# A change to a kernel

A Trainium2 kernel in raw Bass. Each change is traced through the code before it is run; then its result is given, and at the end why.

## The inputs

From the reference program:

~~~python
kernel_name = 'mk_macaron_d1_jaxref_r8_867f2d'
_drawn_inputs = setup_inputs
def setup_inputs(seed: int=0):
    np.random.seed(seed)
    _w = jnp.asarray
    def _L0_attn_setup():
        import jax, jax.numpy as jnp
        import numpy as np
        B, L, D = (2, 256, 128)
        H, HD = (16, 64)
        LD = 32
        key = jax.random.key(seed)
        ks = jax.random.split(key, 6)
        s = lambda fan_in: 1.0 / np.sqrt(fan_in)
        x_bld = jax.random.normal(ks[0], (B, L, D), dtype=jnp.float32)
        Wq = jax.random.normal(ks[1], (D, H, HD), dtype=jnp.float32) * s(D)
        Wkv_down = jax.random.normal(ks[2], (D, LD), dtype=jnp.float32) * s(D)
        Wk_up = jax.random.normal(ks[3], (LD, H, HD), dtype=jnp.float32) * s(LD)
        Wv_up = jax.random.normal(ks[4], (LD, H, HD), dtype=jnp.float32) * s(LD)
        Wout = jax.random.normal(ks[5], (H, HD, D), dtype=jnp.float32) * s(H * HD)
        return {'x_bld': x_bld, 'Wq': Wq, 'Wkv_down': Wkv_down, 'Wk_up': Wk_up, 'Wv_up': Wv_up, 'Wout': Wout}
    _L0_attn_in = _L0_attn_setup()
    def _L0_ffn_setup():
        import jax, jax.numpy as jnp
        import numpy as np
        INT4_QMAX = 7.0
        def simulate_quantize_int4(w):
            scale = jnp.max(jnp.abs(w)) / INT4_QMAX
            q = jnp.clip(jnp.round(w / scale), -8.0, 7.0)
            return q * scale
        key = jax.random.key(seed)
        k_x, k_w, k_bias, k_a, k_b = jax.random.split(key, 5)
        d_in, features, rank = (128, 128, 16)
        x = jax.random.normal(k_x, (4, 1024, d_in), dtype=jnp.float32)
        kernel = jax.random.normal(k_w, (d_in, features), dtype=jnp.float32)
        bias = jax.random.normal(k_bias, (features,), dtype=jnp.float32)
        a = jax.random.normal(k_a, (d_in, rank), dtype=jnp.float32) * (1.0 / np.sqrt(d_in))
        b = jax.random.normal(k_b, (rank, features), dtype=jnp.float32) * 0.01
        return {'x': x, 'kernel': kernel, 'bias': bias, 'a': a, 'b': b}
    _L0_ffn_in = _L0_ffn_setup()
    _d = {'L0_attn_x_bld': _L0_attn_in['x_bld'], 'L0_attn_Wq': _L0_attn_in['Wq'], 'L0_attn_Wkv_down': _L0_attn_in['Wkv_down'], 'L0_attn_Wk_up': _L0_attn_in['Wk_up'], 'L0_attn_Wv_up': _L0_attn_in['Wv_up'], 'L0_attn_Wout': _L0_attn_in['Wout'], 'L0_ffn_kernel': _L0_ffn_in['kernel'], 'L0_ffn_bias': _L0_ffn_in['bias'], 'L0_ffn_a': _L0_ffn_in['a'], 'L0_ffn_b': _L0_ffn_in['b']}
    _x0 = _d['L0_attn_x_bld']
    _d['L0_attn_x_bld'] = jax.random.normal(jax.random.fold_in(jax.random.key(seed), 1), (16, 512, 128), dtype=_x0.dtype)
    del _x0
    return _d
def setup_inputs(seed=0):
    import zlib
    import numpy as np
    out = dict(_drawn_inputs(seed))
    spreads = {}
    factors = {'L0_ffn_a': 8.0, 'L0_ffn_b': 8.0}
    for name, (base, spread) in spreads.items():
        noise = np.random.default_rng([zlib.crc32(name.encode()), seed]).standard_normal(out[name].shape)
        drawn = base * np.exp(spread * noise) if base else spread * noise
        out[name] = jnp.asarray(drawn.astype(out[name].dtype))
    for name, factor in factors.items():
        out[name] = (out[name] * factor).astype(out[name].dtype)
    return out
~~~

## The kernel

This version passes the check below. Parts that the changes do not touch are left out, as marked.

~~~python
from contextlib import ExitStack
import concourse.bass as bass
from concourse import mybir
F32 = mybir.dt.float32
F32R = mybir.dt.float32r
ALU = mybir.AluOpType
ACT = mybir.ActivationFunctionType
AX = mybir.AxisListType
P = 128
B, L, D = 16, 512, 128
H, HD, LD = 16, 64, 32
RANK = 16
TT = L // P
HG = P // LD
G = H // HG
EPS = 1e-5
QMAX = 7.0
MASKED = -3.0e38
ROUND = 1.5 * 2.0 ** 23
KS = 3 * LD
KM = KS + 1
F_UNITS = 9
HALF = H // 2
RING = 3
MAX_TILES = HALF * TT
A_DELAY = 6
A_ORDER = ([(0, i) for i in range(MAX_TILES)] + [(1, i) for i in range(A_DELAY)] + [(0, None)]
           + [(1, i) for i in range(A_DELAY, MAX_TILES)] + [(1, None)])
A_UNITS = len(A_ORDER)
A_TURNS = A_UNITS // RING
MAX_T = [A_ORDER.index((half, None)) for half in range(2)]
T_UNITS = 3
STEPS = G * TT
SCORES = STEPS * HG
DMA = 16
Q_DMAS = 3 * HG
def wait_batch(eng, sem, t, off, per, k):
    if isinstance(t, int):
        if t * per + off * per + k > 0:
            eng.wait_ge(sem, t * per + off * per + k)
    else:
        eng.wait_ge(sem, t * per + (off * per + k))
def nth(par):
    return DMA // 2, DMA - DMA // 2 * par
def units_of(s):
    first, n = 2, STEPS - 2
    return [] if s < first else list(range((s - first) * (A_UNITS - 1) // n, (s - first + 1) * (A_UNITS - 1) // n))
FRONT_AT = {1: 0, 2: 1, 4: 2, 5: 3, 6: 4, 7: 5, 8: 6, 9: 7, 10: 8}
TAIL_AT = {3: 0, 5: 1, 6: 2}
def macaron_block(nc, x, wq, wkv_down, wk_up, wv_up, wout, ffn_w, ffn_bias, ffn_a, ffn_b, out):
    ctx = ExitStack()
    with ctx:
        def sb(name, shape, dt=F32):
            return ctx.enter_context(nc.sbuf_tensor(name, shape, dt))
        def sem(name):
            return ctx.enter_context(nc.semaphore(name))
# ... lines 57 to 84 left out
        x1_back = sb("x1_back", [P, TT, D])
        x2 = sb("x2", [P, TT, D])
        x2b = sb("x2b", [P, TT, D])
        x3 = sb("x3", [P, TT, D])
# ... lines 89 to 92 left out
        t_stats = sb("t_stats", [P, TT, 6])
        t_mv = sb("t_mv", [P, TT, 2])
        t_var = sb("t_var", [P, TT])
        t_rstd = sb("t_rstd", [P, TT])
        xn = sb("xn", [P, TT, D])
        xn_t = sb("xn_t", [P, L])
        xn3 = sb("xn3", [P, TT, D])
        xn3_t = sb("xn3_t", [P, L])
        q_high = sb("q_high", [P, G, L], F32R)
        q_low = sb("q_low", [P, G, L], F32R)
        lat_staged = sb("lat_staged", [P, TT, LD])
# ... lines 104 to 106 left out
        lat = [sb(f"lat{i}", [P, TT, LD]) for i in range(2)]
        maxima = sb("maxima", [P, H * TT])
        max_t = [sb(f"max_t{i}", [HALF * TT, P], F32R) for i in range(2)]
        probs = [sb(f"probs{i}", [P, HG, L]) for i in range(2)]
        den = sb("den", [P, L])
        den_inv = sb("den_inv", [P, L])
        den_spread = sb("den_spread", [P, G, L])
        y_sb = sb("y_sb", [P, G, L])
        banks = [ctx.enter_context(nc.psum_tensor(f"bank{i}", [P, L], F32)) for i in range(8)]
        ring, (aux, score0, score1, y_bank, den_bank) = banks[:RING], banks[RING:]
        scores = [score0, score1]
        w_loaded = sem("w_loaded")
# ... lines 119 to 129 left out
        f_full = sem("f_full")
        f_free = sem("f_free")
        qh_made = sem("qh_made")
        kh_made = sem("kh_made")
        x1_saved = [sem("x1_saved0"), sem("x1_saved1")]
        x1_loaded = sem("x1_loaded")
        q_stacked = [sem("q_stacked0"), sem("q_stacked1")]
        keys_landed = sem("keys_landed")
        lat_landed = sem("lat_landed")
# ... lines 139 to 142 left out
        exp_done = sem("exp_done")
        p_ready = sem("p_ready")
        pv_done = sem("pv_done")
        y_free = sem("y_free")
        den_free = sem("den_free")
        den_made = sem("den_made")
        y_normed = sem("y_normed")
        t_dve = sem("t_dve")
        t_moments = sem("t_moments")
        t_pool = sem("t_pool")
        t_rstd_made = sem("t_rstd_made")
        x2b_made = sem("x2b_made")
        t_normed = sem("t_normed")
        t_full = sem("t_full")
        t_free = sem("t_free")
        out_stored = sem("out_stored")
        waits_passed = sem("waits_passed")
        def wait_batch_alone(eng, sem, t, off, per, k):
            wait_batch(eng, sem, t, off, per, k)
            eng.sem_inc(waits_passed, 1)
        def stages(t):
            known = isinstance(t, int)
            return [not known or 0 <= t + off < B for off in (0, 1, 2, -1)]
        LOOP_FROM, LOOP_TO = 2, B - 4
        def rounds(eng, one_round):
            for t in range(-2, LOOP_FROM):
                one_round(t, t % 2)
            with eng.Fori(LOOP_FROM, LOOP_TO, 2) as t:
                one_round(t, 0)
                one_round(t + 1, 1)
            for t in range(LOOP_TO, B + 1):
                one_round(t, t % 2)
        block = ctx.enter_context(nc.Block())
        @block.sync
        def _(sp):
# ... lines 178 to 188 left out
            def one_round(t, par):
                attend, top, prep, end = stages(t)
                def place_max(half):
                    wait_batch_alone(sp, a_free[MAX_T[half] % RING], t, 1 - half, A_TURNS, MAX_T[half] // RING + 1)
                    dst = q_stack[(1 + half + par) % 2][KS:KM, half * HALF:(half + 1) * HALF, :]
                    sp.dma_start(dst.rearrange("o h (i q) -> o (h i) q", q=P).bitcast(F32),
                                 max_t[half][:].bitcast(F32)).then_inc(max_landed[half], DMA)
                if attend:
                    place_max(1)
                if end:
                    wait_batch_alone(sp, x1_saved[1 - par], t, -1, *nth(1 - par))
                    wait_batch_alone(sp, t_free, t, -2, T_UNITS, 1)
                    sp.dma_start(x1_back[:], out_tiles[t - 1]).then_inc(x1_loaded, DMA)
                if not isinstance(t, int) or t + 3 < B:
                    wait_batch_alone(sp, f_normed, t, 1, 2, 1)
                    wait_batch_alone(sp, xb_made, t, 1, 1, 1)
                    sp.dma_start(x_in[:, 1 - par], x_tiles[t + 3]).then_inc(x_loaded[1 - par], DMA)
# ... lines 206 to 224 left out
                if prep:
                    wait_batch_alone(sp, f_free, t, 2, F_UNITS, 8)
                    wait_batch_alone(sp, s_full, t, 0, SCORES, SCORES)
                    sp.dma_start(keys[par][0:KS, :].bitcast(F32), keys_staged[:].bitcast(F32)).then_inc(keys_landed, DMA)
                    stack_queries(1)
                    wait_batch_alone(sp, f_free, t, 2, F_UNITS, 9)
                    wait_batch_alone(sp, pv_done, t, 0, STEPS, STEPS)
                    sp.dma_start(lat[par][:], lat_staged[:]).then_inc(lat_landed, DMA)
            rounds(sp, one_round)
            sp.wait_ge(out_stored, DMA * B)
            for saved in x1_saved:
                sp.wait_ge(saved, DMA * B // 2)
        @block.gpsimd
        def _(pool):
# ... lines 239 to 252 left out
            def one_round(t, par):
                attend, top, prep, end = stages(t)
                def rstd(moments, per, k, off, mv, var, out_, chain, done):
                    wait_batch_alone(pool, moments, t, off, per, k)
                    nc.gpsimd.tensor_scalar(var, mv, EPS, None, ALU.add).then_inc(chain, 1)
                    wait_batch(pool, chain, t, off, per, k)
                    nc.gpsimd.tensor_tensor(out_, var, neg_half[:], ALU.pow).then_inc(done, 1)
                for s in range(STEPS):
                    if prep and s == 0:
                        wait_batch(pool, x_loaded[par], t, 2, *nth(par))
                        wait_batch(pool, f_free, t, 1, F_UNITS, 2)
                        nc.gpsimd.tensor_tensor(xb[:], x_in[:, par], half_bias[:, None, :].broadcast_to([P, TT, D]),
                                                ALU.add).then_inc(xb_made, 1)
                        rstd(f_moments, 2, 1, 2, f_mv[:, 0, :, 1], f_var[:, 0], f_rstd[:, 0], f_pool, f_rstd_made)
                    if attend:
                        n = min(P, L)
                        wait_batch_alone(pool, exp_done, t, 0, SCORES, HG * (s + 1))
                        diag = probs[s % 2][:, :, 0:n]
                        nc.gpsimd.affine_select(out=diag, in_=diag, compare_op=ALU.is_ge, fill=0.0, base=0,
                                                pattern=[[0, HG], [1, n]], channel_multiplier=-1).then_inc(p_ready, 1)
                    if end and s == 3:
                        rstd(t_moments, 1, 1, -1, t_mv[:, :, 1], t_var[:], t_rstd[:], t_pool, t_rstd_made)
                    if prep and s == 2:
                        rstd(f_moments, 2, 2, 2, f_mv[:, 1, :, 1], f_var[:, 1], f_rstd[:, 1], f_pool, f_rstd_made)
                    if end and s == 4:
                        wait_batch(pool, t_free, t, -1, T_UNITS, 1)
                        nc.gpsimd.tensor_tensor(x2b[:], x2[:], half_bias[:, None, :].broadcast_to([P, TT, D]),
                                                ALU.add).then_inc(x2b_made, 1)
            rounds(pool, one_round)
        @block.scalar
        def _(act):
            def one_round(t, par):
                attend, top, prep, end = stages(t)
                def read_max(half):
                    v = MAX_T[half]
                    wait_batch(act, a_full, t, 1 - half, A_UNITS, v + 1)
                    wait_batch(act, max_landed[half], t, 1 - half, DMA, 0)
                    nc.scalar.activation(max_t[half][:], ring[v % RING][0:MAX_TILES, 0:P], ACT.Copy,
                                         scale=-1.0).then_inc(a_free[v % RING], 1)
                def exp(s, e):
                    n = L - P * (s % TT)
                    u = HG * s + e
                    wait_batch(act, s_full, t, 0, SCORES, u + 1)
                    if e == 0:
                        wait_batch(act, pv_done, t, 0, STEPS, s - 1)
                    nc.scalar.activation(probs[s % 2][:, e, 0:n], scores[u % 2][:, 0:n], ACT.Exp).then_inc(exp_done, 1)
                def read_y(g):
                    wait_batch(act, pv_done, t, 0, STEPS, TT * (g + 1))
                    if g == 0:
                        wait_batch(act, t_full, t, -1, T_UNITS, 1)
                    nc.scalar.activation(y_sb[:, g, :], y_bank[:], ACT.Copy).then_inc(y_free, 1)
                if attend:
                    read_max(1)
                for s in range(STEPS):
                    if attend:
                        exp(s, 0)
                        exp(s, 1)
                    if top and MAX_T[0] in units_of(s):
                        read_max(0)
                    if attend:
                        exp(s, 2)
                        exp(s, 3)
                        if s and s % TT == 0:
                            read_y(s // TT - 1)
                    if end and s == 5:
                        wait_batch(act, t_full, t, -1, T_UNITS, 2)
                        nc.scalar.activation(xn3_t[:], aux[:], ACT.Copy).then_inc(t_free, 1)
                    if prep:
                        if s in (1, 4):
                            wait_batch(act, f_full, t, 2, F_UNITS, 1 if s == 1 else 3)
                            nc.scalar.activation(xn_t[:], aux[:], ACT.Copy).then_inc(f_free, 1)
                        if 5 <= s < 5 + G:
                            g = s - 5
                            wait_batch(act, f_full, t, 2, F_UNITS, 4 + g)
                            wait_batch(act, q_stacked[g // 2], t, 2, Q_DMAS * DMA, 0)
                            nc.scalar.activation(q_high[:, g, :], aux[:], ACT.Copy).then_inc(qh_made, 1)
                        if s == 9:
                            wait_batch(act, f_full, t, 2, F_UNITS, 8)
                            wait_batch(act, keys_landed, t, 2, DMA, 0)
                            nc.scalar.activation(keys_staged[:], aux[0:KS, :], ACT.Copy).then_inc(kh_made, 1)
                        if s == 10:
                            wait_batch(act, f_full, t, 2, F_UNITS, 9)
                            wait_batch(act, lat_landed, t, 2, DMA, 0)
                            nc.scalar.activation(lat_staged[:].rearrange("p i c -> p (i c)"), aux[:, 0:TT * LD],
                                                 ACT.Copy).then_inc(f_free, 1)
                if attend:
                    read_y(G - 1)
                    nc.scalar.activation(den[:], den_bank[:], ACT.Copy).then_inc(den_free, 1)
            rounds(act, one_round)
        @block.tensor
        def _(pe):
            pe.wait_ge(w_loaded, 11 * DMA)
            pe.wait_ge(const_made, 9 + G)
            for j in range(H // 2):
                nc.tensor.transpose(ring[j // 4][:, (j % 4) * P:(j % 4 + 1) * P], wq_in[:, j * P:(j + 1) * P], identity[:])
# ... lines 348 to 365 left out
            def one_round(t, par):
                attend, top, prep, end = stages(t)
                def score(s, e):
                    g, j = divmod(s, TT)
                    u = HG * s + e
                    if e == 0 and j == 0 and g % 2 == 0:
                        wait_batch(pe, max_landed[g // 2], t, 0, DMA, DMA)
                    wait_batch(pe, exp_done, t, 0, SCORES, u - 1)
                    nc.tensor.matmul(scores[u % 2][:, 0:L - P * j], keys[par][:, j * P:(j + 1) * P],
                                     q_stack[par][:, g * HG + e, j * P:L], start=True, stop=True).then_inc(s_full, 1)
                def weigh_latents(s):
                    g, j = divmod(s, TT)
                    wait_batch(pe, p_ready, t, 0, STEPS, s + 1)
                    if s == 0:
                        wait_batch(pe, lat_landed, t, 0, DMA, DMA)
                    if j == 0:
                        wait_batch(pe, y_free, t, 0, G, g)
                    for e in range(HG):
                        nc.tensor.matmul(y_bank[e * LD:(e + 1) * LD, j * P:L], lat[par][:, j, :],
                                         probs[s % 2][:, e, 0:L - P * j], start=(j == 0), stop=(j == TT - 1))
                def weigh_ones(s):
                    g, j = divmod(s, TT)
                    if s == 0:
                        wait_batch(pe, den_free, t, 0, 1, 0)
                    for e in range(HG):
                        last = nc.tensor.matmul(den_bank[e * LD:(e + 1) * LD, j * P:L], group_ones[:, g, :],
                                                probs[s % 2][:, e, 0:L - P * j], start=(s == 0), stop=(s == STEPS - 1))
                    last.then_inc(pv_done, 1)
                def max_unit(v):
                    half, i = A_ORDER[v]
                    off, bank = 1, ring[v % RING]
                    if v == MAX_T[1]:
                        off = 0
                    wait_batch(pe, a_free[v % RING], t, off, A_TURNS, v // RING)
                    if i is None:
                        for w in (v - 1, v - 2):
                            wait_batch(pe, a_free[w % RING], t, off, A_TURNS, w // RING + 1)
                        nc.tensor.transpose(bank[0:MAX_TILES, 0:P], maxima[:, half * MAX_TILES:(half + 1) * MAX_TILES],
                                            identity[:]).then_inc(a_full, 1)
                        return
                    if i == 0:
                        wait_batch(pe, q_stacked[half], t, 1, Q_DMAS * DMA, Q_DMAS * DMA)
                        if half == 0:
                            wait_batch(pe, keys_landed, t, 1, DMA, DMA)
                    h, j = half * HALF + i // TT, i % TT
                    nc.tensor.matmul(bank[:, 0:P * (j + 1)], q_stack[1 - par][0:KS, h, j * P:(j + 1) * P],
                                     keys[1 - par][0:KS, 0:P * (j + 1)], start=True, stop=True).then_inc(a_full, 1)
                def front_unit(u):
                    wait_batch(pe, f_free, t, 2, F_UNITS, u)
                    if end and u in (2, 3, 4):
                        wait_batch(pe, t_free, t, -1, T_UNITS, u - 1)
                    if u in (0, 2):
                        wait_batch(pe, f_normed, t, 2, 2, 1 + u // 2)
                        for i in range(TT):
                            last = nc.tensor.transpose(aux[:, i * P:(i + 1) * P], xn[:, i, :], identity[:])
                    elif u == 1:
                        for i in range(TT):
                            last = nc.tensor.matmul(aux[:, i * D:(i + 1) * D], xn_t[:, i * P:(i + 1) * P], w_ffn[:],
                                                    start=True, stop=True)
                    elif u < 7:
                        w = w_query[:, 2 * (u - 3):2 * (u - 2)].rearrange("p j e c -> p (j e c)")
                        last = nc.tensor.matmul(aux[:], w, xn_t[:], start=True, stop=True)
                    elif u == 7:
                        last = nc.tensor.matmul(aux[0:KS, :], wkv3[:].rearrange("p r c -> p (r c)"), xn_t[:],
                                                start=True, stop=True)
                    else:
                        for i in range(TT):
                            last = nc.tensor.matmul(aux[:, i * LD:(i + 1) * LD], xn_t[:, i * P:(i + 1) * P],
                                                    wkv3[:, 0, :], start=True, stop=True)
                    last.then_inc(f_full, 1)
                def tail_unit(u):
                    wait_batch(pe, t_free, t, -1, T_UNITS, u)
                    if prep:
                        wait_batch(pe, f_free, t, 2, F_UNITS, u + 2)
                    elif u == 0:
                        pe.wait_ge(f_free, F_UNITS * B)
                    if u == 0:
                        wait_batch(pe, y_normed, t, -1, 1, 1)
                        for i in range(TT):
                            for g in range(G):
                                last = nc.tensor.matmul(aux[:, i * D:(i + 1) * D], y_sb[:, g, i * P:(i + 1) * P],
                                                        w_out[:, g, :], start=(g == 0), stop=(g == G - 1))
                    elif u == 1:
                        wait_batch(pe, t_normed, t, -1, 1, 1)
                        for i in range(TT):
                            last = nc.tensor.transpose(aux[:, i * P:(i + 1) * P], xn3[:, i, :], identity[:])
                    else:
                        for i in range(TT):
                            last = nc.tensor.matmul(aux[:, i * D:(i + 1) * D], xn3_t[:, i * P:(i + 1) * P], w_ffn[:],
                                                    start=True, stop=True)
                    last.then_inc(t_full, 1)
                if attend:
                    max_unit(MAX_T[1])
                for s in range(STEPS):
                    tiles = units_of(s) if top else []
                    if attend:
                        score(s, 0)
                        score(s, 1)
                    for v in tiles[:2]:
                        max_unit(v)
                    if attend:
                        score(s, 2)
                        if s:
                            weigh_latents(s - 1)
                    for v in tiles[2:4]:
                        max_unit(v)
                    if attend:
                        score(s, 3)
                        if s:
                            weigh_ones(s - 1)
                    for v in tiles[4:]:
                        max_unit(v)
                    if end and s in TAIL_AT:
                        tail_unit(TAIL_AT[s])
                    if prep and s in FRONT_AT:
                        front_unit(FRONT_AT[s])
                if attend:
                    weigh_latents(STEPS - 1)
                    weigh_ones(STEPS - 1)
            rounds(pe, one_round)
        @block.vector
        def _(dve):
            nc.vector.memset(keys[0][KS:KM, :].bitcast(F32), 1.0).then_inc(const_made, 1)
            nc.vector.memset(keys[1][KS:KM, :].bitcast(F32), 1.0).then_inc(const_made, 1)
            dve.wait_ge(w_loaded, 11 * DMA)
            nc.vector.tensor_scalar(half_bias[:], half_bias[:], 0.5, None, ALU.mult).then_inc(w_dve, 1)
# ... lines 492 to 500 left out
            def link(ins):
                chain[0] += 1
                ins.then_inc(w_chain, 1)
                dve.wait_ge(w_chain, chain[0])
# ... lines 505 to 521 left out
            def one_round(t, par):
                attend, top, prep, end = stages(t)
                def moments(src, stats, mv, chain, per, k, off, done):
                    for i in range(TT):
                        last = nc.vector.bn_stats(stats[:, i, :], src[:, i, :])
                    last.then_inc(chain, 1)
                    wait_batch_alone(dve, chain, t, off, per, k)
                    for i in range(TT):
                        last = nc.vector.bn_aggr(mv[:, i, :], stats[:, i, :])
                    last.then_inc(done, 1)
                def normalise(dst, src, mv, rstd):
                    for i in range(TT):
                        last = nc.vector.tensor_scalar(dst[:, i, :], src[:, i, :], mv[:, i, 0:1], rstd[:, i:i + 1],
                                                       ALU.subtract, ALU.mult)
                    return last
                def max_unit(v):
                    half, i = A_ORDER[v]
                    if i is None:
                        return
                    h, j = half * HALF + i // TT, i % TT
                    n = P * (j + 1)
                    wait_batch_alone(dve, a_full, t, 1, A_UNITS, v + 1)
                    bank = ring[v % RING][:, 0:n]
                    nc.vector.tensor_tensor_reduce(out=bank, in0=bank, in1=corner[:, L - n:],
                                                   scale=1.0, scalar=MASKED, op0=ALU.add, op1=ALU.max,
                                                   accum_out=maxima[:, h * TT + j:h * TT + j + 1]).then_inc(a_free[v % RING], 1)
                def normalise_y():
                    wait_batch(dve, den_free, t, -1, 1, 1)
                    nc.vector.reciprocal(den_inv[:], den[:]).then_inc(den_made, 1)
                    wait_batch_alone(dve, den_made, t, -1, 2, 1)
                    for g in range(G):
                        last = nc.vector.stream_shuffle(den_spread[:, g, :], den_inv[:], [g] * LD)
                    last.then_inc(den_made, 1)
                    wait_batch(dve, den_made, t, -1, 2, 2)
                    nc.vector.tensor_tensor(y_sb[:], y_sb[:], den_spread[:], ALU.mult).then_inc(y_normed, 1)
                for s in range(STEPS):
                    if top:
                        for v in units_of(s):
                            max_unit(v)
                    if end and s == 0:
                        normalise_y()
                    if end and s == 3:
                        wait_batch(dve, t_full, t, -1, T_UNITS, 1)
                        wait_batch(dve, x1_loaded, t, -1, DMA, DMA)
                        nc.vector.tensor_tensor(x2[:].rearrange("p i d -> p (i d)"), aux[:],
                                                x1_back[:].rearrange("p i d -> p (i d)"), ALU.add).then_inc(t_free, 1)
                        wait_batch(dve, t_free, t, -1, T_UNITS, 1)
                        moments(x2, t_stats, t_mv, t_dve, 1, 1, -1, t_moments)
                    if end and s == 5:
                        wait_batch(dve, t_rstd_made, t, -1, 1, 1)
                        normalise(xn3, x2, t_mv, t_rstd).then_inc(t_normed, 1)
                    if end and s == 6:
                        wait_batch(dve, t_full, t, -1, T_UNITS, 3)
                        wait_batch(dve, x2b_made, t, -1, 1, 1)
                        wait_batch(dve, out_stored, t, -1, DMA, 0)
                        nc.vector.tensor_tensor(x3[:].rearrange("p i d -> p (i d)"), aux[:],
                                                x2b[:].rearrange("p i d -> p (i d)"), ALU.add).then_inc(t_free, 1)
                    if prep:
                        if s == 0:
                            wait_batch(dve, x_loaded[par], t, 2, *nth(par))
                            moments(x_in[:, par], f_stats[:, 0], f_mv[:, 0], f_dve, 2, 1, 2, f_moments)
                        if s == 1:
                            wait_batch(dve, f_rstd_made, t, 2, 2, 1)
                            wait_batch(dve, f_full, t, 1, F_UNITS, 3)
                            normalise(xn, x_in[:, par], f_mv[:, 0], f_rstd[:, 0]).then_inc(f_normed, 1)
                        if s == 2:
                            wait_batch(dve, f_full, t, 2, F_UNITS, 2)
                            wait_batch(dve, xb_made, t, 2, 1, 1)
                            wait_batch(dve, x1_saved[par], t, 0, *nth(par))
                            nc.vector.tensor_tensor(x1[:, par].rearrange("p i d -> p (i d)"), aux[:],
                                                    xb[:].rearrange("p i d -> p (i d)"), ALU.add).then_inc(f_free, 1)
                            wait_batch(dve, f_free, t, 2, F_UNITS, 2)
                            moments(x1[:, par], f_stats[:, 1], f_mv[:, 1], f_dve, 2, 2, 2, f_moments)
                        if s == 4:
                            wait_batch(dve, f_rstd_made, t, 2, 2, 2)
                            normalise(xn, x1[:, par], f_mv[:, 1], f_rstd[:, 1]).then_inc(f_normed, 1)
                        if 5 <= s < 5 + G:
                            g = s - 5
                            wait_batch(dve, qh_made, t, 2, G, g + 1)
                            nc.vector.tensor_tensor(q_low[:, g, :], aux[:], q_high[:, g, :].bitcast(F32),
                                                    ALU.subtract).then_inc(f_free, 1)
                        if s == 9:
                            wait_batch(dve, kh_made, t, 2, 1, 1)
                            low = keys_staged[LD:2 * LD, :]
                            nc.vector.tensor_tensor(low, aux[LD:2 * LD, :], low.bitcast(F32),
                                                    ALU.subtract).then_inc(f_free, 1)
            rounds(dve, one_round)
_INS = ['L0_attn_x_bld', 'L0_attn_Wq', 'L0_attn_Wkv_down', 'L0_attn_Wk_up', 'L0_attn_Wv_up', 'L0_attn_Wout',
        'L0_ffn_kernel', 'L0_ffn_bias', 'L0_ffn_a', 'L0_ffn_b']
_OUTS = [((16, 512, 128), 'float32')]
def kernel(**inputs):
# ... lines 613 to 618 left out
    for name in _INS:
        a = _np.ascontiguousarray(inputs[name])
        arrays[f"in_{name}_dram"] = a
        args.append(nc.dram_tensor(f"in_{name}_dram", a.shape, _mybir.dt.from_np(a.dtype), kind="ExternalInput").ap())
    for i, (shape, dtype) in enumerate(_OUTS):
        dt = _mybir.dt.from_np(_np.dtype(dtype))
        args.append(nc.dram_tensor(f"out_{i}_dram", shape, dt, kind="ExternalOutput").ap())
# ... lines 626 to 630 left out
~~~

## The check

Each version is built for the chip and then run in the instruction-level simulator with its race detector on. The run must end, and the outputs must be finite and agree with the reference within bounds. A version can fail by a data race, a semaphore race, a deadlock, NaN or inf, wrong values, a read of memory that it has not written, or a refusal by the build. The simulator fills memory that was never written with NaN and refuses most reads of bytes that still belong to an earlier tile.

## Change 1, to the kernel above

~~~diff
--- before.py
+++ after.py
@@ -45,8 +45,10 @@
 def units_of(s):
     first, n = 2, STEPS - 2
     return [] if s < first else list(range((s - first) * (A_UNITS - 1) // n, (s - first + 1) * (A_UNITS - 1) // n))
-FRONT_AT = {1: 0, 2: 1, 4: 2, 5: 3, 6: 4, 7: 5, 8: 6, 9: 7, 10: 8}
-TAIL_AT = {3: 0, 5: 1, 6: 2}
+FRONT_AT = [2, 3, 5, 7, 8, 10, 12, 13, 14]
+TAIL_AT = [6, 9, 11]
+LAG = 2
+BUFS = 4
 def macaron_block(nc, x, wq, wkv_down, wk_up, wv_up, wout, ffn_w, ffn_bias, ffn_a, ffn_b, out):
     ctx = ExitStack()
     with ctx:
@@ -107,11 +109,11 @@
         lat = [sb(f"lat{i}", [P, TT, LD]) for i in range(2)]
         maxima = sb("maxima", [P, H * TT])
         max_t = [sb(f"max_t{i}", [HALF * TT, P], F32R) for i in range(2)]
-        probs = [sb(f"probs{i}", [P, HG, L]) for i in range(2)]
+        probs = [sb(f"probs{i}", [P, HG, L]) for i in range(BUFS)]
         den = sb("den", [P, L])
         den_inv = sb("den_inv", [P, L])
-        den_spread = sb("den_spread", [P, G, L])
         y_sb = sb("y_sb", [P, G, L])
+        y_norm = sb("y_norm", [P, G, L])
         banks = [ctx.enter_context(nc.psum_tensor(f"bank{i}", [P, L], F32)) for i in range(8)]
         ring, (aux, score0, score1, y_bank, den_bank) = banks[:RING], banks[RING:]
         scores = [score0, score1]
@@ -195,6 +197,10 @@
                                  max_t[half][:].bitcast(F32)).then_inc(max_landed[half], DMA)
                 if attend:
                     place_max(1)
+                if top:
+                    wait_batch_alone(sp, f_free, t, 1, F_UNITS, 9)
+                    wait_batch_alone(sp, pv_done, t, -1, STEPS, STEPS)
+                    sp.dma_start(lat[1 - par][:], lat_staged[:]).then_inc(lat_landed, DMA)
                 if end:
                     wait_batch_alone(sp, x1_saved[1 - par], t, -1, *nth(1 - par))
                     wait_batch_alone(sp, t_free, t, -2, T_UNITS, 1)
@@ -227,9 +233,6 @@
                     wait_batch_alone(sp, s_full, t, 0, SCORES, SCORES)
                     sp.dma_start(keys[par][0:KS, :].bitcast(F32), keys_staged[:].bitcast(F32)).then_inc(keys_landed, DMA)
                     stack_queries(1)
-                    wait_batch_alone(sp, f_free, t, 2, F_UNITS, 9)
-                    wait_batch_alone(sp, pv_done, t, 0, STEPS, STEPS)
-                    sp.dma_start(lat[par][:], lat_staged[:]).then_inc(lat_landed, DMA)
             rounds(sp, one_round)
             sp.wait_ge(out_stored, DMA * B)
             for saved in x1_saved:
@@ -267,14 +270,14 @@
                     if attend:
                         n = min(P, L)
                         wait_batch_alone(pool, exp_done, t, 0, SCORES, HG * (s + 1))
-                        diag = probs[s % 2][:, :, 0:n]
+                        diag = probs[s % BUFS][:, :, 0:n]
                         nc.gpsimd.affine_select(out=diag, in_=diag, compare_op=ALU.is_ge, fill=0.0, base=0,
                                                 pattern=[[0, HG], [1, n]], channel_multiplier=-1).then_inc(p_ready, 1)
-                    if end and s == 3:
+                    if end and s == 7:
                         rstd(t_moments, 1, 1, -1, t_mv[:, :, 1], t_var[:], t_rstd[:], t_pool, t_rstd_made)
-                    if prep and s == 2:
+                    if prep and s == 4:
                         rstd(f_moments, 2, 2, 2, f_mv[:, 1, :, 1], f_var[:, 1], f_rstd[:, 1], f_pool, f_rstd_made)
-                    if end and s == 4:
+                    if end and s == 8:
                         wait_batch(pool, t_free, t, -1, T_UNITS, 1)
                         nc.gpsimd.tensor_tensor(x2b[:], x2[:], half_bias[:, None, :].broadcast_to([P, TT, D]),
                                                 ALU.add).then_inc(x2b_made, 1)
@@ -294,50 +297,48 @@
                     u = HG * s + e
                     wait_batch(act, s_full, t, 0, SCORES, u + 1)
                     if e == 0:
-                        wait_batch(act, pv_done, t, 0, STEPS, s - 1)
-                    nc.scalar.activation(probs[s % 2][:, e, 0:n], scores[u % 2][:, 0:n], ACT.Exp).then_inc(exp_done, 1)
-                def read_y(g):
-                    wait_batch(act, pv_done, t, 0, STEPS, TT * (g + 1))
+                        wait_batch(act, pv_done, t, 0, STEPS, s - BUFS + 1)
+                    nc.scalar.activation(probs[s % BUFS][:, e, 0:n], scores[u % 2][:, 0:n], ACT.Exp).then_inc(exp_done, 1)
+                def read_y(off, g):
+                    wait_batch(act, pv_done, t, off, STEPS, TT * (g + 1))
                     if g == 0:
-                        wait_batch(act, t_full, t, -1, T_UNITS, 1)
+                        wait_batch(act, y_normed, t, off - 1, G, G)
                     nc.scalar.activation(y_sb[:, g, :], y_bank[:], ACT.Copy).then_inc(y_free, 1)
-                if attend:
-                    read_max(1)
                 for s in range(STEPS):
                     if attend:
                         exp(s, 0)
+                    if s == LAG and end:
+                        read_y(-1, G - 1)
+                        nc.scalar.activation(den[:], den_bank[:], ACT.Copy).then_inc(den_free, 1)
+                    if s > LAG and (s - LAG) % TT == 0 and attend:
+                        read_y(0, (s - LAG) // TT - 1)
+                    if s == 1 and attend:
+                        read_max(1)
+                    if top and s and MAX_T[0] in units_of(s - 1):
+                        read_max(0)
+                    if attend:
                         exp(s, 1)
-                    if top and MAX_T[0] in units_of(s):
-                        read_max(0)
-                    if attend:
-                        exp(s, 2)
-                        exp(s, 3)
-                        if s and s % TT == 0:
-                            read_y(s // TT - 1)
-                    if end and s == 5:
+                    if end and s - 1 == TAIL_AT[1]:
                         wait_batch(act, t_full, t, -1, T_UNITS, 2)
                         nc.scalar.activation(xn3_t[:], aux[:], ACT.Copy).then_inc(t_free, 1)
-                    if prep:
-                        if s in (1, 4):
-                            wait_batch(act, f_full, t, 2, F_UNITS, 1 if s == 1 else 3)
+                    if prep and s - 1 in FRONT_AT:
+                        u = FRONT_AT.index(s - 1)
+                        wait_batch(act, f_full, t, 2, F_UNITS, u + 1)
+                        if u in (0, 2):
                             nc.scalar.activation(xn_t[:], aux[:], ACT.Copy).then_inc(f_free, 1)
-                        if 5 <= s < 5 + G:
-                            g = s - 5
-                            wait_batch(act, f_full, t, 2, F_UNITS, 4 + g)
-                            wait_batch(act, q_stacked[g // 2], t, 2, Q_DMAS * DMA, 0)
-                            nc.scalar.activation(q_high[:, g, :], aux[:], ACT.Copy).then_inc(qh_made, 1)
-                        if s == 9:
-                            wait_batch(act, f_full, t, 2, F_UNITS, 8)
+                        elif 3 <= u < 3 + G:
+                            wait_batch(act, q_stacked[(u - 3) // 2], t, 2, Q_DMAS * DMA, 0)
+                            nc.scalar.activation(q_high[:, u - 3, :], aux[:], ACT.Copy).then_inc(qh_made, 1)
+                        elif u == 3 + G:
                             wait_batch(act, keys_landed, t, 2, DMA, 0)
                             nc.scalar.activation(keys_staged[:], aux[0:KS, :], ACT.Copy).then_inc(kh_made, 1)
-                        if s == 10:
-                            wait_batch(act, f_full, t, 2, F_UNITS, 9)
+                        elif u == 4 + G:
                             wait_batch(act, lat_landed, t, 2, DMA, 0)
                             nc.scalar.activation(lat_staged[:].rearrange("p i c -> p (i c)"), aux[:, 0:TT * LD],
                                                  ACT.Copy).then_inc(f_free, 1)
-                if attend:
-                    read_y(G - 1)
-                    nc.scalar.activation(den[:], den_bank[:], ACT.Copy).then_inc(den_free, 1)
+                    if attend:
+                        exp(s, 2)
+                        exp(s, 3)
             rounds(act, one_round)
         @block.tensor
         def _(pe):
@@ -373,23 +374,23 @@
                     wait_batch(pe, exp_done, t, 0, SCORES, u - 1)
                     nc.tensor.matmul(scores[u % 2][:, 0:L - P * j], keys[par][:, j * P:(j + 1) * P],
                                      q_stack[par][:, g * HG + e, j * P:L], start=True, stop=True).then_inc(s_full, 1)
-                def weigh_latents(s):
+                def weigh_latents(off, s):
                     g, j = divmod(s, TT)
-                    wait_batch(pe, p_ready, t, 0, STEPS, s + 1)
+                    wait_batch(pe, p_ready, t, off, STEPS, s + 1)
                     if s == 0:
-                        wait_batch(pe, lat_landed, t, 0, DMA, DMA)
+                        wait_batch(pe, lat_landed, t, off, DMA, DMA)
                     if j == 0:
-                        wait_batch(pe, y_free, t, 0, G, g)
+                        wait_batch(pe, y_free, t, off, G, g)
                     for e in range(HG):
-                        nc.tensor.matmul(y_bank[e * LD:(e + 1) * LD, j * P:L], lat[par][:, j, :],
-                                         probs[s % 2][:, e, 0:L - P * j], start=(j == 0), stop=(j == TT - 1))
-                def weigh_ones(s):
+                        nc.tensor.matmul(y_bank[e * LD:(e + 1) * LD, j * P:L], lat[(par + off) % 2][:, j, :],
+                                         probs[s % BUFS][:, e, 0:L - P * j], start=(j == 0), stop=(j == TT - 1))
+                def weigh_ones(off, s):
                     g, j = divmod(s, TT)
                     if s == 0:
-                        wait_batch(pe, den_free, t, 0, 1, 0)
+                        wait_batch(pe, den_free, t, off, 1, 0)
                     for e in range(HG):
                         last = nc.tensor.matmul(den_bank[e * LD:(e + 1) * LD, j * P:L], group_ones[:, g, :],
-                                                probs[s % 2][:, e, 0:L - P * j], start=(s == 0), stop=(s == STEPS - 1))
+                                                probs[s % BUFS][:, e, 0:L - P * j], start=(s == 0), stop=(s == STEPS - 1))
                     last.then_inc(pv_done, 1)
                 def max_unit(v):
                     half, i = A_ORDER[v]
@@ -412,8 +413,9 @@
                                      keys[1 - par][0:KS, 0:P * (j + 1)], start=True, stop=True).then_inc(a_full, 1)
                 def front_unit(u):
                     wait_batch(pe, f_free, t, 2, F_UNITS, u)
-                    if end and u in (2, 3, 4):
-                        wait_batch(pe, t_free, t, -1, T_UNITS, u - 1)
+                    turns = sum(s <= FRONT_AT[u] for s in TAIL_AT)
+                    if end:
+                        wait_batch(pe, t_free, t, -1, T_UNITS, turns)
                     if u in (0, 2):
                         wait_batch(pe, f_normed, t, 2, 2, 1 + u // 2)
                         for i in range(TT):
@@ -436,14 +438,15 @@
                 def tail_unit(u):
                     wait_batch(pe, t_free, t, -1, T_UNITS, u)
                     if prep:
-                        wait_batch(pe, f_free, t, 2, F_UNITS, u + 2)
+                        turns = sum(s < TAIL_AT[u] for s in FRONT_AT)
+                        wait_batch(pe, f_free, t, 2, F_UNITS, turns)
                     elif u == 0:
                         pe.wait_ge(f_free, F_UNITS * B)
                     if u == 0:
-                        wait_batch(pe, y_normed, t, -1, 1, 1)
+                        wait_batch(pe, y_normed, t, -1, G, G)
                         for i in range(TT):
                             for g in range(G):
-                                last = nc.tensor.matmul(aux[:, i * D:(i + 1) * D], y_sb[:, g, i * P:(i + 1) * P],
+                                last = nc.tensor.matmul(aux[:, i * D:(i + 1) * D], y_norm[:, g, i * P:(i + 1) * P],
                                                         w_out[:, g, :], start=(g == 0), stop=(g == G - 1))
                     elif u == 1:
                         wait_batch(pe, t_normed, t, -1, 1, 1)
@@ -454,34 +457,36 @@
                             last = nc.tensor.matmul(aux[:, i * D:(i + 1) * D], xn3_t[:, i * P:(i + 1) * P], w_ffn[:],
                                                     start=True, stop=True)
                     last.then_inc(t_full, 1)
-                if attend:
-                    max_unit(MAX_T[1])
                 for s in range(STEPS):
                     tiles = units_of(s) if top else []
+                    off, back = (0, s - LAG) if s >= LAG else (-1, s - LAG + STEPS)
+                    weigh = attend if s >= LAG else end
                     if attend:
                         score(s, 0)
+                    for v in tiles[:1]:
+                        max_unit(v)
+                    if attend:
                         score(s, 1)
-                    for v in tiles[:2]:
+                    if weigh:
+                        weigh_latents(off, back)
+                    for v in tiles[1:2]:
                         max_unit(v)
                     if attend:
                         score(s, 2)
-                        if s:
-                            weigh_latents(s - 1)
                     for v in tiles[2:4]:
                         max_unit(v)
+                    if weigh:
+                        weigh_ones(off, back)
                     if attend:
                         score(s, 3)
-                        if s:
-                            weigh_ones(s - 1)
+                        if s == 0:
+                            max_unit(MAX_T[1])
                     for v in tiles[4:]:
                         max_unit(v)
                     if end and s in TAIL_AT:
-                        tail_unit(TAIL_AT[s])
+                        tail_unit(TAIL_AT.index(s))
                     if prep and s in FRONT_AT:
-                        front_unit(FRONT_AT[s])
-                if attend:
-                    weigh_latents(STEPS - 1)
-                    weigh_ones(STEPS - 1)
+                        front_unit(FRONT_AT.index(s))
             rounds(pe, one_round)
         @block.vector
         def _(dve):
@@ -545,37 +550,58 @@
                     nc.vector.tensor_tensor_reduce(out=bank, in0=bank, in1=corner[:, L - n:],
                                                    scale=1.0, scalar=MASKED, op0=ALU.add, op1=ALU.max,
                                                    accum_out=maxima[:, h * TT + j:h * TT + j + 1]).then_inc(a_free[v % RING], 1)
-                def normalise_y():
-                    wait_batch(dve, den_free, t, -1, 1, 1)
-                    nc.vector.reciprocal(den_inv[:], den[:]).then_inc(den_made, 1)
-                    wait_batch_alone(dve, den_made, t, -1, 2, 1)
-                    for g in range(G):
-                        last = nc.vector.stream_shuffle(den_spread[:, g, :], den_inv[:], [g] * LD)
-                    last.then_inc(den_made, 1)
-                    wait_batch(dve, den_made, t, -1, 2, 2)
-                    nc.vector.tensor_tensor(y_sb[:], y_sb[:], den_spread[:], ALU.mult).then_inc(y_normed, 1)
+                def invert(k):
+                    if k == 0:
+                        wait_batch(dve, den_free, t, -1, 1, 1)
+                    part = slice(k * L // 2, (k + 1) * L // 2)
+                    nc.vector.reciprocal(den_inv[:, part], den[:, part]).then_inc(den_made, 1)
+                def spread(g):
+                    if g == 0:
+                        wait_batch_alone(dve, den_made, t, -1, 2 + G, 2)
+                    nc.vector.stream_shuffle(y_norm[:, g, :], den_inv[:], [g] * LD).then_inc(den_made, 1)
+                def scale_y(g):
+                    wait_batch(dve, den_made, t, -1, 2 + G, 3 + g)
+                    if g == 0:
+                        wait_batch(dve, y_free, t, -1, G, G)
+                    nc.vector.tensor_tensor(y_norm[:, g, :], y_sb[:, g, :], y_norm[:, g, :],
+                                            ALU.mult).then_inc(y_normed, 1)
                 for s in range(STEPS):
-                    if top:
-                        for v in units_of(s):
-                            max_unit(v)
-                    if end and s == 0:
-                        normalise_y()
-                    if end and s == 3:
-                        wait_batch(dve, t_full, t, -1, T_UNITS, 1)
-                        wait_batch(dve, x1_loaded, t, -1, DMA, DMA)
-                        nc.vector.tensor_tensor(x2[:].rearrange("p i d -> p (i d)"), aux[:],
-                                                x1_back[:].rearrange("p i d -> p (i d)"), ALU.add).then_inc(t_free, 1)
-                        wait_batch(dve, t_free, t, -1, T_UNITS, 1)
-                        moments(x2, t_stats, t_mv, t_dve, 1, 1, -1, t_moments)
-                    if end and s == 5:
-                        wait_batch(dve, t_rstd_made, t, -1, 1, 1)
-                        normalise(xn3, x2, t_mv, t_rstd).then_inc(t_normed, 1)
-                    if end and s == 6:
-                        wait_batch(dve, t_full, t, -1, T_UNITS, 3)
-                        wait_batch(dve, x2b_made, t, -1, 1, 1)
-                        wait_batch(dve, out_stored, t, -1, DMA, 0)
-                        nc.vector.tensor_tensor(x3[:].rearrange("p i d -> p (i d)"), aux[:],
-                                                x2b[:].rearrange("p i d -> p (i d)"), ALU.add).then_inc(t_free, 1)
+                    tiles = units_of(s) if top else []
+                    for v in tiles[:2]:
+                        max_unit(v)
+                    if end:
+                        if s in (LAG, LAG + 1):
+                            invert(s - LAG)
+                        elif s == LAG + 2:
+                            spread(0)
+                            spread(1)
+                        elif s == LAG + 3:
+                            scale_y(0)
+                            scale_y(1)
+                        elif s == TAIL_AT[0] + 1:
+                            wait_batch(dve, t_full, t, -1, T_UNITS, 1)
+                            wait_batch(dve, x1_loaded, t, -1, DMA, DMA)
+                            nc.vector.tensor_tensor(x2[:].rearrange("p i d -> p (i d)"), aux[:],
+                                                    x1_back[:].rearrange("p i d -> p (i d)"), ALU.add).then_inc(t_free, 1)
+                            wait_batch(dve, t_free, t, -1, T_UNITS, 1)
+                            moments(x2, t_stats, t_mv, t_dve, 1, 1, -1, t_moments)
+                        elif s == TAIL_AT[1]:
+                            wait_batch(dve, t_rstd_made, t, -1, 1, 1)
+                            normalise(xn3, x2, t_mv, t_rstd).then_inc(t_normed, 1)
+                        elif s == TAIL_AT[2] + 1:
+                            wait_batch(dve, t_full, t, -1, T_UNITS, 3)
+                            wait_batch(dve, x2b_made, t, -1, 1, 1)
+                            wait_batch(dve, out_stored, t, -1, DMA, 0)
+                            nc.vector.tensor_tensor(x3[:].rearrange("p i d -> p (i d)"), aux[:],
+                                                    x2b[:].rearrange("p i d -> p (i d)"), ALU.add).then_inc(t_free, 1)
+                    for v in tiles[2:4]:
+                        max_unit(v)
+                    if end and s == LAG + 2:
+                        spread(2)
+                        spread(3)
+                    if end and s == LAG + 3:
+                        scale_y(2)
+                        scale_y(3)
                     if prep:
                         if s == 0:
                             wait_batch(dve, x_loaded[par], t, 2, *nth(par))
@@ -584,7 +610,7 @@
                             wait_batch(dve, f_rstd_made, t, 2, 2, 1)
                             wait_batch(dve, f_full, t, 1, F_UNITS, 3)
                             normalise(xn, x_in[:, par], f_mv[:, 0], f_rstd[:, 0]).then_inc(f_normed, 1)
-                        if s == 2:
+                        if s == FRONT_AT[1] + 1:
                             wait_batch(dve, f_full, t, 2, F_UNITS, 2)
                             wait_batch(dve, xb_made, t, 2, 1, 1)
                             wait_batch(dve, x1_saved[par], t, 0, *nth(par))
@@ -592,19 +618,21 @@
                                                     xb[:].rearrange("p i d -> p (i d)"), ALU.add).then_inc(f_free, 1)
                             wait_batch(dve, f_free, t, 2, F_UNITS, 2)
                             moments(x1[:, par], f_stats[:, 1], f_mv[:, 1], f_dve, 2, 2, 2, f_moments)
-                        if s == 4:
+                        if s == FRONT_AT[2]:
                             wait_batch(dve, f_rstd_made, t, 2, 2, 2)
                             normalise(xn, x1[:, par], f_mv[:, 1], f_rstd[:, 1]).then_inc(f_normed, 1)
-                        if 5 <= s < 5 + G:
-                            g = s - 5
+                        if s - 1 in FRONT_AT[3:3 + G]:
+                            g = FRONT_AT.index(s - 1) - 3
                             wait_batch(dve, qh_made, t, 2, G, g + 1)
                             nc.vector.tensor_tensor(q_low[:, g, :], aux[:], q_high[:, g, :].bitcast(F32),
                                                     ALU.subtract).then_inc(f_free, 1)
-                        if s == 9:
+                        if s == FRONT_AT[3 + G] + 1:
                             wait_batch(dve, kh_made, t, 2, 1, 1)
                             low = keys_staged[LD:2 * LD, :]
                             nc.vector.tensor_tensor(low, aux[LD:2 * LD, :], low.bitcast(F32),
                                                     ALU.subtract).then_inc(f_free, 1)
+                    for v in tiles[4:]:
+                        max_unit(v)
             rounds(dve, one_round)
 _INS = ['L0_attn_x_bld', 'L0_attn_Wq', 'L0_attn_Wkv_down', 'L0_attn_Wk_up', 'L0_attn_Wv_up', 'L0_attn_Wout',
         'L0_ffn_kernel', 'L0_ffn_bias', 'L0_ffn_a', 'L0_ffn_b']
~~~

### Trace

1. The hunks, in diff order.
- Constants: `FRONT_AT`=[2,3,5,7,8,10,12,13,14], `TAIL_AT`=[6,9,11], `LAG`=2, `BUFS`=4.
- Buffers: four `probs`; `den_spread` goes, `y_norm` of the same size comes.
- SP: the `lat` load moves from the end of a `prep` round to the start of the next (`top`) round, now into `lat[1 - par]`.
- Pool: `probs[s % BUFS]`; rstd at s=7 and s=4; `x2b` at s=8.
- ACT: `exp`, `read_y(off, g)`, `den`, `read_max` and the aux reads are re-placed.
- PE: weighing runs two steps late and crosses rounds; aux turns are computed; `max_unit(MAX_T[1])` follows score(0,3).
- DVE: `normalise_y` becomes `invert`, `spread`, `scale_y`; max tiles are split in three groups; front and tail reads move.

2. Constants: STEPS=16, A_UNITS=66, A_TURNS=22, MAX_T=[38,65]. `units_of` gives s=2: 0-3, s=3: 4-8, s=9: 32-36, s=10: 37-40, s=11: 41-45, s=15: 60-64. Every step from 2 has 4 or 5 tiles; unit 65 is left for the next round.

3. Do the lagged indices name the right data? At s=0,1 `off, back` is (-1,14), (-1,15); at s=2 (0,0); at s=15 (0,13). Round t=0 has `end` false, so it skips s=0,1. Round 16 has `end` only and does 14 and 15 of batch 15. `lat[(par + off) % 2]` gives batch t-1's parity. All 16 steps of each batch are weighed once.

4. `probs` reuse. exp(s,0) waits `pv_done` at 16t+s-3, which covers step s-4. For s=0 that is 12 steps and one more of batch t-1, the old holder of slot 0. For s=3 it is 16t, met at PE step 1. In general PE step s-2 provides it, before score(s,0). Pool's in-place select precedes `p_ready`, which PE waits for. No overwrite and no cycle.

5. `y_bank` and `den_bank`. read_y(0,g) runs at ACT s=6,10,14 for g=0,1,2, waiting `pv_done` 4, 8, 12; these come from PE steps 5, 9, 13. weigh_latents(4) at PE step 6 waits `y_free` 4t+1, and ACT posts it after exp(6,0), whose score precedes. read_y(-1,3) at s=2 waits `pv_done` 16t, from PE step 1. Then weigh_latents(0) waits `y_free` 4t and weigh_ones(0) waits `den_free` t. Both come between exp(2,0) and exp(2,1), with no DVE wait in the way. `pv_done` sits on the last ones matmul, and the Trainium skill's TensorE page says matmuls complete in program order, so the latents are covered too.

6. Does anything overwrite `y_sb` or `den` too early? read_y(0,0) waits `y_normed` at 4(t-1)+4, meaning all four scalings of batch t-1 in DVE step 5 of this round. The later g writes follow on ACT. read_y(-1,3) belongs to the same batch, already behind that wait. The next `den` write is behind it too, and `y_normed` follows both reciprocals. The removed `t_full` wait guarded PE's read of `y_sb`; PE now reads `y_norm`.

7. `y_norm` and `den_inv`. Per batch `den_made` gets 2 reciprocals and 4 shuffles, matching `2 + G`. The first shuffle waits for 2, and scale g waits for 3+g, so each same-engine dependence has a semaphore. `y_free` G is waited before reading `y_sb`. The tail waits `y_normed` G. The next round's shuffle follows this round's DVE wait on `t_full` 1 at s=7, after the tail's read of `y_norm`. Closed.

8. `lat`. Round t waits `f_free` 9(t+1)+9, staged in round t-1, then `pv_done` 16t. The latter frees `lat[1 - par]` of batch t-1. Round -1 loads batch 0 into lat[0]; round 14 loads batch 15. PE needs `lat_landed` 16(t+1) in round t, provided in round t-1. ACT's staging at s=15 waits 16(t+2), provided by this round's load. Could SP be stuck before it? Only `place_max(1)` precedes it, waiting for ACT s=1, itself fed by unit 65 at PE step 0.

9. Aux turns. Order on PE: F0@2 F1@3 F2@5 T0@6 F3@7 F4@8 T1@9 F5@10 T2@11 F6@12 F7@13 F8@14. Front waits on `t_free` are 0,0,0,1,1,2,3,3,3; tail waits on `f_free` are 3,5,6. Each equals the other chain's completed turns. ACT reads F0, F2 at s=3,6, queries at 8,9,11,13, keys at 14, latents at 15; T1 at 10. DVE reads F1 at 4, queries at 8,9,11,13, keys at 14, T0 at 7, T2 at 12. Every reader is one step after its unit, and the last fits in s=15. With `prep` false, T0 waits all 144 `f_free`, reached in round 13.

10. Moved norms. DVE s=4 makes moments 2, Pool s=4 the rstd, DVE s=5 the norm, PE F2 at s=5 uses it. T0 moments at DVE 7, Pool 7, DVE 9, PE T1 at 9. Pool 7 waits exp(7,3), hence PE units 25 and 26, which need tiles 22 and 23; DVE does both before its tail block at s=7. `x2b` at Pool 8 waits `t_free` 3(t-1)+1, which also implies the last round's x3 read; DVE 12 waits `x2b_made`. No cycle.

11. Ring. Unit 38 runs in PE step 10 and waits tiles 35, 36, 37; 37 is in DVE's `tiles[:2]`. `read_max(0)` is at ACT s=11 after exp(11,0). Unit 41 needs that bank after score(11,0), so the release is reachable. In a middle trip, PE's first tile of step s needs the tile three back, which DVE does in step s-1's `tiles[:2]` or `tiles[2:4]`, before its `prep` wait on ACT. Tile 34 needs 31, in DVE 8's `tiles[4:]`, behind `qh_made` of ACT 8; ACT 8 needs only PE steps 7 and 8. Unit 65 waits 62, 63, 64 with off 0, finished in the previous DVE round. Unit 2 waits `a_free[2]` 22(t+1), supplied by `read_max(1)` at ACT s=1.

12. Space: `probs` grows by 16 KiB per partition; some of the buffer allocations are left out, so the total cannot be formed. The printed buffers plus two 32 KiB `q_stack` tensors leave room for it to fit. The new operands are fp32 SBUF tensors on VectorE with at most two inputs at partition 0, which the Trainium skill's VectorE page permits.

13. Weighing: no race, miscount or cycle appears. The riskiest new access is ACT's write of `y_sb` during the overlapped rounds, closed by `wait_batch(act, y_normed, t, off - 1, G, G)`; next is the `lat` load, closed by the `pv_done` wait at off -1. The forecast is a pass, with remaining doubt in unseen SP lines and space.

Verdict before the run: it passes the check (chance of passing: 88 in 100).

### Result

The version passed the check.

## Why change 1 passed

A near version deadlocked:

~~~text
DeadlockException: Deadlock detected!
simulate(): machine quiescent with 44 timeline(s) still parked — deadlock:
  core 0 I-1639: parked on SemWait { wait: SyncWait { sync_type: semaphore, id: 144, ant_name: Some("t_full"), wait_mode: sem_ge_imm, wait_value: Some(1), wait_reg: None }, receive_overhead_ns: 8 }
  core 0 I-229: parked on SemWait { wait: SyncWait { sync_type: semaphore, id: 145, ant_name: Some("t_free"), wait_mode: sem_ge_imm, wait_value: Some(3), wait_reg: None }, receive_overhead_ns: 0 }
[cut]
~~~

From that version to this one (the hunks that bear on the fault; one other is left out):

~~~diff
--- before.py
+++ after.py
@@ -113,6 +113,6 @@
         den = sb("den", [P, L])
         den_inv = sb("den_inv", [P, L])
-        den_spread = sb("den_spread", [P, G, L])
         y_sb = sb("y_sb", [P, G, L])
+        y_norm = sb("y_norm", [P, G, L])
         banks = [ctx.enter_context(nc.psum_tensor(f"bank{i}", [P, L], F32)) for i in range(8)]
         ring, (aux, score0, score1, y_bank, den_bank) = banks[:RING], banks[RING:]
@@ -303,5 +303,5 @@
                     wait_batch(act, pv_done, t, off, STEPS, TT * (g + 1))
                     if g == 0:
-                        wait_batch(act, t_full, t, off - 1, T_UNITS, 1)
+                        wait_batch(act, y_normed, t, off - 1, G, G)
                     nc.scalar.activation(y_sb[:, g, :], y_bank[:], ACT.Copy).then_inc(y_free, 1)
                 for s in range(STEPS):
@@ -447,5 +447,5 @@
                         for i in range(TT):
                             for g in range(G):
-                                last = nc.tensor.matmul(aux[:, i * D:(i + 1) * D], y_sb[:, g, i * P:(i + 1) * P],
+                                last = nc.tensor.matmul(aux[:, i * D:(i + 1) * D], y_norm[:, g, i * P:(i + 1) * P],
                                                         w_out[:, g, :], start=(g == 0), stop=(g == G - 1))
                     elif u == 1:
@@ -559,10 +559,10 @@
                     if g == 0:
                         wait_batch_alone(dve, den_made, t, -1, 2 + G, 2)
-                    nc.vector.stream_shuffle(den_spread[:, g, :], den_inv[:], [g] * LD).then_inc(den_made, 1)
+                    nc.vector.stream_shuffle(y_norm[:, g, :], den_inv[:], [g] * LD).then_inc(den_made, 1)
                 def scale_y(g):
                     wait_batch(dve, den_made, t, -1, 2 + G, 3 + g)
                     if g == 0:
                         wait_batch(dve, y_free, t, -1, G, G)
-                    nc.vector.tensor_tensor(y_sb[:, g, :], y_sb[:, g, :], den_spread[:, g, :],
+                    nc.vector.tensor_tensor(y_norm[:, g, :], y_sb[:, g, :], y_norm[:, g, :],
                                             ALU.mult).then_inc(y_normed, 1)
                 for s in range(STEPS):
~~~

The place most easily broken is PE step 6. `weigh_latents(0, 4)` waits there for `y_free` 4t+1, which ACT posts in `read_y(0, 0)` at its own step 6. Tail unit 0 comes only at the end of PE step 6.

The near version made that read wait for `t_full`, which tail unit 0 raises. ACT waits for `t_full`, while PE, held in `weigh_latents`, waits for `y_free`: a cycle. In round 1 the value is 3·0+1 = 1, which agrees with the parked `t_full` wait of 1. That wait is likely ACT's, though DVE's residual add asks for the same value and the message names no engine. The `t_free` wait of 3 is likely downstream, since batch 0's tail never ran. In round 0 the value is −2, so no wait is issued.

The passing line is `wait_batch(act, y_normed, t, off - 1, G, G)`. The four scalings end in DVE step 5 and need `y_free` 4t, posted at ACT step 2, and nothing from PE step 6. The earlier wait is safe because the product goes to `y_norm`, which the tail matmul reads, so `y_sb` is free once scaled. The rule comes from the code: each in-order queue must reach the increment before a wait that depends on it.

On a chip. No chip run of this version is shown, and a pass in the simulator leaves that open.

The trace in hindsight. The forecast was right. Steps 5 and 6 decided it: PE's wait on `y_free` 4t+1 at step 6, and the four scalings in DVE step 5. They were never joined into the statement that the `y_normed` wait needs nothing from PE step 6. Step 6 treated the wait as protection of `y_sb` and did not test what waiting for tail unit 0 would have done.

Step 12 rests on left-out allocations; the pass settles that space suffices. Step 8 considers only `place_max(1)` of the same round ahead of the `lat` load; SP lines are partly left out, and the pass settles that SP does not stall in the simulator.

To carry over. When work is lagged across steps on several in-order queues, check for each buffer-free wait that its increment is issued before the point where the producing queue waits for something that the same reader posts only behind that buffer-free wait; freeing the source early needs a separate destination for the later consumer.
